# A change to a kernel

A Trainium2 kernel in raw Bass. Each change is traced through the code before it is run; then its result is given, and at the end why.

## The kernel

This version passes the check below. Parts that the changes do not touch are left out, as marked.

~~~python
from contextlib import ExitStack
from dataclasses import dataclass
import numpy as np
import concourse.bass as bass
import concourse.mybir as mybir
F32, BF16, I32 = mybir.dt.float32, mybir.dt.bfloat16, mybir.dt.int32
U32 = mybir.dt.uint32
ALU, ACT, AX = mybir.AluOpType, mybir.ActivationFunctionType, mybir.AxisListType
B, T, D, S2 = 4, 512, 256, 1601
N = B * T
H, HD = 16, 16
NE, FF = 8, 1024
P = 128
TT = T // P
NT = N // P
DC = D // P
FC = FF // P
KT = -(-S2 // P)
# ... lines 19 to 22 left out
CHUNKS = [(c, min(512, S2 - c)) for c in range(0, S2, 512)]
DMA = 16
class Signal:
    def __init__(self, kn, name, step):
        self.sem = kn.ctx.enter_context(kn.nc.semaphore(name))
        self.step, self.base = step, 0
    def at(self, n):
        return self.base + n * self.step
    def close(self, n):
        self.base += n * self.step
class Kernel:
    def __init__(self, nc, ctx):
        self.nc, self.ctx = nc, ctx
        self.n_names, self.semas = 0, {}
        self.own = {}
    def sbuf(self, ctx, name, shape, dt=F32):
        self.n_names += 1
        return ctx.enter_context(self.nc.sbuf_tensor(f"{name}_{self.n_names}", shape, dt))
    def psum(self, ctx, name, shape, dt=F32):
        self.n_names += 1
        return ctx.enter_context(self.nc.psum_tensor(f"{name}_{self.n_names}", shape, dt))
    def sema(self, name, step=1):
        if name not in self.semas:
            self.semas[name] = Signal(self, name, step)
        return self.semas[name]
    def settle(self, eng, name, instruction):
        own = self.sema(name)
        instruction.then_inc(own.sem, 1)
        own.close(1)
        eng.wait_ge(own.sem, own.base)
        return own.base
    def fence(self, *ends):
        nc = self.nc
        for sem, value in ends:
# ... lines 57 to 78 left out
    dve, (_, n_pow, n_x, n_turned, n_kept) = kn.nc.vector, norm_signals(kn, of)
# ... lines 80 to 87 left out
    pe, (_, _, n_x, n_turned, n_kept) = kn.nc.tensor, norm_signals(kn, of)
# ... lines 89 to 98 left out
    act, (_, _, _, n_turned, n_kept) = kn.nc.scalar, norm_signals(kn, of)
# ... lines 100 to 104 left out
def norm_close(kn, of):
    for s, n in zip(norm_signals(kn, of), (1, 1, NT, NT, NT)):
# ... lines 107 to 113 stand in the diff
        self.vb = sb("p_vb", [P, 2, 4, D])
        if in_parts:
            self.ks = sb("p_ks", [P, self.RING, 3, 512], BF16)
        if rope is not None:
# ... lines 118 to 135 stand in the diff
                    s += 1
                c["end"] = s
                self.chunks.append(c)
                part.append(c)
            self.parts.append(part)
        self.n, self.n_keys = s, k
        self.keys = [x for c in self.chunks for x in c["keys"]]
        self.loaded = 0
    def ended(self, part):
        return self.parts[part][-1]["end"]
    def keys_of(self, part):
        return [x for c in self.parts[part] for x in c["keys"]]
def prepare_weights_sp(kn, p):
    sp, p_w = kn.nc.sync, kn.sema("p_w", DMA)
    sp.dma_start(p.wk[:], p.w["wk"].rearrange("(c p) n -> p c n", p=P)).then_inc(p_w.sem, DMA)
    sp.dma_start(p.bk[:], p.w["bk"]).then_inc(p_w.sem, DMA)
    sp.dma_start(p.wv[:], p.w["wv"].rearrange("(c p) n -> p c n", p=P)).then_inc(p_w.sem, DMA)
# ... lines 153 to 157 left out
    sp, p_full = kn.nc.sync, kn.sema("p_full")
    for c in p.chunks[p.loaded:upto]:
        f, (c0, n) = c["i"] % 4, CHUNKS[c["n_c"]]
        arrived = kn.sema(f"p_ctx{f}", DMA)
# ... lines 162 to 166 left out
def prepare_sp(kn, p, part):
    sp = kn.nc.sync
    def store(x):
        split, kept = kn.sema("p_split_" + x["by"]), kn.sema(f"p_k{x['k'] % p.RING}", DMA)
        sp.wait_ge(split.sem, split.at(x["n"] + 1))
        c0, n = x["c0"], x["cols"]
        sp.dma_start(kn.dram["kready"][x["b"], :, P * x["j"]:P * x["j"] + P, c0:c0 + n].rearrange("a p k -> p a k"),
                     p.ks[:, x["k"] % p.RING, :, 0:n]).then_inc(kept.sem, DMA)
# ... lines 175 to 181 stand in the diff
                    store(held.pop(0))
    for x in held:
# ... lines 184 to 186 left out
    many = len(p.slots)
    pe.wait_ge(p_w.sem, p_w.at(3))
    for c in p.parts[part]:
        f, (c0, n) = c["i"] % 4, CHUNKS[c["n_c"]]
        arrived = kn.sema(f"p_ctx{f}", DMA)
# ... lines 192 to 208 left out
def prepare_act(kn, p, part):
    act, p_full, p_free, p_w = kn.nc.scalar, kn.sema("p_full"), kn.sema("p_free"), kn.sema("p_w", DMA)
    values = kn.dram["values"]
    many = len(p.slots)
    act.wait_ge(p_w.sem, p_w.at(3))
    for c in p.parts[part]:
        c0, n = CHUNKS[c["n_c"]]
        for x in c["keys"]:
# ... lines 217 to 219 left out
            act.wait_ge(p_full.sem, p_full.at(s + 1))
# ... lines 221 to 235 stand in the diff
        kept = kn.sema(f"p_v{f}", DMA)
# ... lines 237 to 244 left out
def prepare_split(kn, p, pieces, eng, name):
    if not pieces:
        return
    own = name + "_own"
    p_free, done = kn.sema("p_free"), kn.sema("p_split_" + name)
    for x in pieces:
        if x["by"] != name:
            continue
        f, c0, n = x["k"] % p.RING, x["c0"], x["cols"]
        src = o = p.kf[:, f, 0:n]
        eng.wait_ge(p_free.sem, p_free.at(x["s"] + 1))
        if p.rope is not None:
# ... lines 257 to 263 stand in the diff
        split3(kn, eng, own, kn.cst["ones"][:, 0:1].to_broadcast([P, n]), o, src, [p.ks[:, f, k, 0:n] for k in range(3)],
               p.rope is None).then_inc(done.sem, 1)
def prepare_close(kn, p):
# ... lines 267 to 273 left out
    for f in range(4):
        kn.sema(f"p_ctx{f}", DMA).close(n // 4)
    names = []
    for k in range(p.RING):
        many = len(range(k, p.n_keys, p.RING))
# ... lines 279 to 285 stand in the diff
    return [(kn.sema(n).sem, kn.sema(n).base) for n in names]
RUNS = ((0, 0, 3), (3, 1, 2), (5, 2, 1))
R_MASK = 16 * 6
R_MAX = R_MASK + 1
R_ALL = R_MAX + 3
HG = 4
NG = H // HG
QC = T // P
VW = HD + 1
VG = HG * VW + 32 - VW
# ... lines 296 to 301 stand in the diff
    b: int = 0
# ... lines 303 to 308 left out
    what: str = ""
# ... lines 310 to 315 stand in the diff
        self.set_of = {}
        self.units, self.count = [], {}
        self.lead = 8 if mask else 12
        self.lay_out()
    def next(self, name, by=1):
        n = self.count.get(name, 0)
        self.count[name] = n + by
        return n
    def add(self, kind, **f):
        u = Unit(kind, **f)
# ... lines 326 to 333 stand in the diff
            u.s = self.next("s")
        elif kind in ("max", "turn", "sum", "norm", "out", "bias"):
            u.m = self.next("m")
        if kind in ("pv", "turn", "sum", "norm", "take", "peak"):
            u.n = self.next(kind)
        self.units.append(u)
        return u
# ... lines 341 to 349 left out
    def project(self, b, engines, what):
        self.add("begin", b=b, what=what)
        for n_c in range(len(CHUNKS) if what != "q" else 0):
            for c in range(DC if "k" in what else 0):
                self.split("k", b, c, n_c, engines)
                yield
            c0, n = CHUNKS[n_c]
            for k in range(c0 // P, -(-(c0 + n) // P)) if "v" in what and not self.ready else ():
                self.add("v", b=b, k=k, j=n_c, last=k == -(-(c0 + n) // P) - 1)
                yield
            self.add("chunk", b=b, k=n_c, what=what)
        for c in range(DC if "q" in what else 0):
            self.split("q", b, c, 0, engines)
# ... lines 363 to 369 stand in the diff
    def chain(self, *gens):
        for g in gens:
            yield from g
    def normalise(self, g, b):
        self.add("sum", b=b, g=g)
        yield
        self.add("norm", b=b, g=g)
        yield
# ... lines 378 to 381 left out
    def attend(self, g, b, *work):
        given = [0] * len(work)
        for k in range(KT):
            for j in range(HG):
                self.add("s2", b=b, g=g, k=k, j=j)
                n = HG * k + j
                for a, (gen, steps, first, last) in enumerate(work):
                    while n >= first and given[a] * (last - first + 1) < steps * (n - first + 1):
                        given[a] += 1
                        next(gen, None)
            if self.late:
                self.add("pv", **self.late.pop())
            self.late.append(dict(b=b, g=g, k=k))
# ... lines 395 to 397 left out
    def lay_out(self):
        lead, self.late = self.lead, []
# ... lines 400 to 413 stand in the diff
        for n, _ in enumerate(self.maxima(0, 0)):
            if n % 2:
                next(v, None)
        for _ in v:
# ... lines 418 to 435 left out
        peaks = (self.chain(self.maxima(2, B - 1, lead), self.maxima(3, B - 1)), MAX_STEPS, 0, JOBS - 1)
# ... lines 437 to 442 left out
    def lay_out_ready(self):
# ... lines 444 to 453 left out
        for _ in self.maxima(0, 0):
# ... lines 455 to 458 left out
        peaks = (self.chain(self.maxima(1, 0), self.maxima(2, 0, 0, lead)), MAX_STEPS + lead, 0, JOBS - 1)
        last = ()
# ... lines 461 to 478 stand in the diff
        for u in reversed(self.units):
            if u.kind == kind and all(v == {"b": u.b, "g": u.g, "k": u.k, "j": u.j}[n] for n, v in f.items()):
                return u
        return None
def head_attention(kn, w, gate, scale, rope, mask, ready, setup):
    nc = kn.nc
    plan = Plan(rope is not None, mask is not None, ready)
    ctx = ExitStack()
    with ctx:
        sb = lambda name, shape, dt=F32: kn.sbuf(ctx, name, shape, dt)
        a = HeadBuffers()
        a.w, a.gate, a.scale, a.rope, a.mask, a.plan, a.ready = w, gate, scale, rope, mask, plan, ready
        a.setup = setup
        a.wq = sb("wq", [P, DC, D])
        if not ready:
            a.wk, a.wv = (sb(n, [P, DC, D]) for n in ("wk", "wv"))
            ctxb = sb("ctxb", [P, 2, DC, 512])
# ... lines 496 to 502 stand in the diff
        kf = sb("kf", [P, 2, 512])
        kr = sb("kr", [P, 2, 512])
        ks = sb("ks", [P, 2, 3, 512], BF16)
        a.kaug = sb("kaug", [P, NG, HG, S2], BF16)
        a.qaug = sb("qaug", [P, NG, HG, T], BF16)
        a.v = sb("v", [P, KT, NG, VG])
        a.vn = sb("vn", [P, KT, NG, HG, HD])
        a.e_t = sb("e_t", [P, 2, HG, T])
# ... lines 511 to 523 left out
            a.fill = sb("fill", [R_ALL - R_MASK, S2], BF16)
        else:
            a.ctx_at = [ctxb[:, 0, :, :], ctxb[:, 1, :, :], a.e_t[:, 1, 0:2, :], a.e_t[:, 1, 2:4, :]]
# ... lines 527 to 536 stand in the diff
        a.xn = a.ot[:].rearrange("p g (a d) -> p (g a) d", d=D)[:, 0:4, :]
# ... lines 538 to 542 left out
        sig = kn.sema
# ... lines 544 to 558 left out
    def __init__(self):
        self.dmas = {}
def head_dma_counts(a, name):
    a.dmas[name] = a.dmas.get(name, 0) + 1
    return a.dmas[name]
def head_sp(kn, a):
    nc, sp, w, plan = kn.nc, kn.nc.sync, a.w, a.plan
# ... lines 566 to 574 stand in the diff
    a.ctx_of, a.arrived, a.stored_of = {}, {}, {}
# ... lines 576 to 581 left out
        if u.kind in ("k", "v"):
            n_c = u.k if u.kind == "k" else u.j
            kv_units[u.b, n_c] = u
    def context(b, n_c, f):
        c0, n = CHUNKS[n_c]
        if ctx_until[f] is not None:
            sp.wait_ge(s_full.sem, s_full.at(ctx_until[f] + 1))
        sp.dma_start(a.ctx_at[f][:, :, 0:n],
                     w["ctxT"][b, :, c0:c0 + n].rearrange("(c p) n -> p c n", p=P)).then_inc(cd[f].sem, DMA)
        a.ctx_of[b, n_c] = (f, n_of(f"ctx{f}"))
        ctx_until[f] = kv_units[b, n_c].s
# ... lines 593 to 616 stand in the diff
                for n_c in range(2):
                    context(u.b, n_c, (n_c + 1) % 2)
            for by, n in set(a.arrived.values()):
                sp.wait_ge(sig(by, DMA).sem, sig(by, DMA).at(n))
# ... lines 621 to 623 left out
        elif u.kind in ("q", "k"):
            c0, n = CHUNKS[u.k] if u.kind == "k" else (0, T)
            dst = w["kparts"] if u.kind == "k" else w["qparts"]
            sp.wait_ge(split[u.by].sem, split[u.by].at(u.n + 1))
# ... lines 628 to 640 stand in the diff
                read = plan.find("s2", b=u.b - 1, g=u.g, k=KT - 1, j=HG - 1).s
# ... lines 642 to 663 left out
def head_ready_sp(kn, a, n_of):
    sp, w, plan, sig = kn.nc.sync, a.w, a.plan, kn.sema
    rope = a.rope is not None
    s_full, m_free, td, ld, rows, filled = sig("s_full"), sig("m_free"), sig("td", DMA), sig("ld", DMA), sig("rows", DMA), sig("filled")
# ... lines 668 to 677 stand in the diff
                     values[b, 0:KW[-1], KT - 1, :]).then_inc(vl.sem, DMA)
        n_of("vl")
        n_of("vl")
    for u in plan.units:
        if u.kind == "begin" and u.b == 0:
            for t, src in ((a.wq, row(w["wq"])), (a.bq, w["bq"])) + (((a.wqr, row(w["wqr"])), (a.bqr, w["bqr"])) if rope else ()):
# ... lines 684 to 690 stand in the diff
                sp.dma_start(t[r:r + h, :, :, :].rearrange("p g j n -> p (g j) n"),
                             a.fill[0:h, 0:n].rearrange("p (a n) -> p a n", a=1).to_broadcast([h, H, n])).then_inc(rows.sem, DMA)
                n_of("rows")
        elif u.kind == "loads":
# ... lines 695 to 713 stand in the diff
# ... lines 714 to 751 left out
def head_split(kn, a, u, eng, name):
    own = name + "_own"
    s_free, done = kn.sema("s_free"), kn.sema("split_" + name)
    stored = kn.sema(f"stored{u.f}", DMA)
    n = CHUNKS[u.k][1] if u.kind == "k" else T
# ... lines 757 to 768 stand in the diff
    before = a.stored_of[u.kind, u.b, u.k, u.j][1] - 1
    if before:
        eng.wait_ge(stored.sem, stored.at(before))
    split3(kn, eng, own, kn.cst["ones"][:, 0:1].to_broadcast([P, n]), o, src, [ks[:, k, 0:n] for k in range(3)],
           a.rope is None and not live).then_inc(done.sem, 1)
def head_pool(kn, a):
    pool, plan = kn.nc.gpsimd, a.plan
    filled, r_full, m_full, m_free = (kn.sema(n) for n in ("filled", "r_full", "m_full", "m_free"))
# ... lines 777 to 784 left out
    pool.memset(a.nm[:], 0.0).then_inc(filled.sem, 1)
    if not a.ready:
# ... lines 787 to 793 stand in the diff
# ... lines 794 to 803 left out
def head_dve(kn, a):
    dve, plan = kn.nc.vector, a.plan
    m_full, m_free, r_full, nm_full = (kn.sema(n) for n in ("m_full", "m_free", "r_full", "nm_full"))
    ld, td, filled, b_scaled = kn.sema("ld", DMA), kn.sema("td", DMA), kn.sema("filled"), kn.sema("b_scaled")
    bv_made, x_done = kn.sema("bv_made"), kn.sema("x_done")
    x, cst = kn.x, kn.cst
    units = lambda kind: [u for u in plan.units if u.kind == kind]
    turns, outs = units("turn"), units("out")
    ld_q = kn.sema("ld_q", DMA)
    if not a.ready:
        setup_dve(kn)
    else:
        dve.wait_ge(ld_q.sem, ld_q.at(a.dmas["ld_q"]))
# ... lines 817 to 819 left out
# ... lines 820 to 826 stand in the diff
                i = norm_tile_dve(kn, a.stats, n)
            norm_stats_dve(kn, "n", a.stats, i)
            dve.wait_ge(ld_q.sem, ld_q.at(a.dmas["ld_q"]))
            dve.tensor_scalar(a.bq[:], a.bq[:], a.scale, None, ALU.mult).then_inc(b_scaled.sem, 1)
# ... lines 831 to 833 left out
        elif u.kind == "bias":
            dve.wait_ge(ld.sem, ld.at(a.dmas["ld"]))
            for g in range(NG):
                i = dve.tensor_scalar(a.bvr[:, g, :], cst["ones"][:], a.bva[:, g:g + 1], None, ALU.mult)
            i.then_inc(bv_made.sem, 1)
            dve.wait_ge(m_full.sem, m_full.at(u.m + 1))
            dve.tensor_tensor(a.bob[:], a.m_slot[u.m % 2][:, 0:D], a.bob[:], ALU.add).then_inc(m_free.sem, 1)
            dve.wait_ge(m_free.sem, m_free.at(u.m + 1))
            kn.settle(dve, "dve_own", dve.tensor_scalar(a.bob[:], a.bob[:], a.gate, None, ALU.mult))
        elif u.kind == "max":
            j, qc, half = u.k // (2 * QC), u.k // 2 % QC, u.k % 2
# ... lines 845 to 883 left out
def head_pe(kn, a):
    pe, plan, cst = kn.nc.tensor, a.plan, kn.cst
    s_full, s_free, m_full, m_free = (kn.sema(n) for n in ("s_full", "s_free", "m_full", "m_free"))
    pv_done, z_full, r_full, v_taken, nm_full = (kn.sema(n) for n in ("pv_done", "z_full", "r_full", "v_taken", "nm_full"))
    ld_k, ld, rows, td = (kn.sema(n, DMA) for n in ("ld_k", "ld", "rows", "td"))
    b_scaled, bv_made = kn.sema("b_scaled"), kn.sema("bv_made")
    rope = a.rope is not None
# ... lines 891 to 900 left out
        ident = kn.sema("ident", DMA)
        pe.wait_ge(ident.sem, ident.at(1))
        pe.wait_ge(ld_k.sem, ld_k.at(a.dmas["ld_k"]))
    for u in plan.units:
        if u.kind == "mask":
            mask_pe(kn, a)
        elif u.kind == "ln":
            ld_q = kn.sema("ld_q", DMA)
            if not a.ready:
                pe.wait_ge(s_free.sem, s_free.at(u.s))
# ... lines 911 to 917 stand in the diff
# ... lines 918 to 934 left out
            pe.wait_ge(ld.sem, ld.at(a.dmas["ld"]))
# ... lines 936 to 944 left out
                    pe.wait_ge(rows.sem, rows.at(a.dmas["rows"]))
# ... lines 946 to 961 left out
        elif u.kind == "bias":
            slot = take_m(u.m)
            pe.wait_ge(bv_made.sem, bv_made.at(1))
            for g in range(NG):
                m = pe.matmul(slot[:, 0:D], a.bvr[:, g, :], a.woa[:, g, :], start=g == 0, stop=g == NG - 1)
            m.then_inc(m_full.sem, 1)
# ... lines 968 to 1009 left out
def head_act(kn, a):
    act, plan = kn.nc.scalar, a.plan
    s_full, s_free, m_free, pv_done = (kn.sema(n) for n in ("s_full", "s_free", "m_free", "pv_done"))
    z_full, v_taken, b_scaled, filled = (kn.sema(n) for n in ("z_full", "v_taken", "b_scaled", "filled"))
    ld_k = kn.sema("ld_k", DMA)
# ... lines 1015 to 1031 stand in the diff
            bias = (a.bk,) if u.kind == "k" else ((a.bq, a.bqr) if rope else (a.bq,))
# ... lines 1033 to 1085 left out
        sb = lambda name, shape, dt=F32: kn.sbuf(ctx, name, shape, dt)
        a = WideBuffers()
        a.w, a.gate, a.scale = w, gate, 1.0 / D ** 0.5
        a.wq, a.wo = (sb(n, [P, DC, D]) for n in ("wq", "wo"))
        a.bq = sb("bq", [P, DC])
        a.bvb, a.bob = sb("bvb", [P, D]), sb("bob", [P, D])
# ... lines 1092 to 1094 left out
        a.e_t = sb("e_t", [P, 2, S2])
# ... lines 1096 to 1113 left out
    plan, t, y = [], 0, 0
# ... lines 1115 to 1137 left out
    a.plan, a.n_t = plan, t
    a.at = {p[:4]: p[4] for p in plan}
def wide_sp(kn, a):
    sp, w = kn.nc.sync, a.w
    ld = kn.sema("ld", DMA)
# ... lines 1143 to 1145 left out
        sp.dma_start(a.bq[:], w["bq"]).then_inc(ld.sem, DMA)
# ... lines 1147 to 1154 left out
        keys, values = kn.dram["keys"][b], kn.dram["values"][b]
# ... lines 1156 to 1160 left out
    ld, b_scaled, sc_full, peak, exped = (kn.sema("ld", DMA), kn.sema("b_scaled"), kn.sema("sc_full"),
                                          kn.sema("peak"), kn.sema("exped"))
# ... lines 1163 to 1166 left out
    for kind, b, qc, k0, n in a.plan:
        u, nth = qc % 2, b * QC + qc
# ... lines 1169 to 1191 left out
    pe, cst = kn.nc.tensor, kn.cst
    ld, b_scaled, sc_full, peak, exped = (kn.sema("ld", DMA), kn.sema("b_scaled"), kn.sema("sc_full"),
                                          kn.sema("peak"), kn.sema("exped"))
# ... lines 1195 to 1200 left out
    for kind, b, k, n_c, n in a.plan:
        nth = b * QC + k
# ... lines 1203 to 1255 left out
    for kind, b, k, n_c, n in a.plan:
        nth = b * QC + k
# ... lines 1258 to 1286 left out
QG = 4
QN = NT // QG
class QuantBuffers:
    pass
def quantised_linear(kn, weight, hadamard, gate, ahead, rope):
    ctx = ExitStack()
    with ctx:
        sb = lambda name, shape, dt=F32: kn.sbuf(ctx, name, shape, dt)
# ... lines 1295 to 1302 left out
        a.sc = sb("sc", [P, 2, 4, QG])
# ... lines 1304 to 1312 stand in the diff
        a.slots = [s[:] for s in a.t_slot + a.y_slot]
# ... lines 1314 to 1322 left out
        kn.sema("ld", DMA).close(2)
# ... lines 1324 to 1327 left out
def quant_sp(kn, a):
    sp, ld, zeroed = kn.nc.sync, kn.sema("ld", DMA), kn.sema("zeroed", DMA)
# ... lines 1330 to 1334 left out
    for part in range(len(a.p.parts)):
        prepare_sp(kn, a.p, part)
        for n in range(min(XTILES, 6 * part), min(XTILES, 6 * part + 6)):
# ... lines 1338 to 1347 stand in the diff
        pool.wait_ge(levels.sem, levels.at(i + 1))
        if i >= 2:
# ... lines 1350 to 1364 stand in the diff
    ld, wq_made, h_free, levels = kn.sema("ld", DMA), kn.sema("wq_made"), kn.sema("h_free"), kn.sema("levels")
# ... lines 1366 to 1402 left out
    split = lambda part: prepare_split(kn, a.p, a.p.keys_of(part), dve, "dve")
# ... lines 1404 to 1422 left out
    pe, cst = kn.nc.tensor, kn.cst
    ld, wq_made, xc_made, xq_made = kn.sema("ld", DMA), kn.sema("wq_made"), kn.sema("xc_made"), kn.sema("xq_made")
# ... lines 1425 to 1516 left out
def experts(kn, w, gate, kind, ahead):
    ctx = ExitStack()
    with ctx:
        sb = lambda name, shape, dt=F32: kn.sbuf(ctx, name, shape, dt)
        a = ExpertBuffers()
        a.w, a.gate, a.kind, a.gated = w, gate, kind, kind == "selu"
# ... lines 1523 to 1547 left out
        a.h_slot = [kn.psum(ctx, f"h{i}", [P, FC * P]) for i in range(2)]
        a.y_slot = [kn.psum(ctx, f"y{i}", [P, 512]) for i in range(2)]
# ... lines 1550 to 1556 stand in the diff
            a.next_stats = sb("next_stats", [P, NT, 6])
        a.xn_part = a.hT[:, 0, :, :].rearrange("p f n -> p (f n)").rearrange("p (g d) -> p g d", d=D)
        a.dmas = {}
# ... lines 1560 to 1577 left out
    a.dmas[name] = a.dmas.get(name, 0) + 1
# ... lines 1579 to 1582 left out
    sp, w = kn.nc.sync, a.w
# ... lines 1584 to 1611 left out
    def load(m):
        if m >= 2:
            sp.wait_ge(t_full.sem, t_full.at(m - 1))
        sp.dma_start(a.xt[:, m % 2, :], kn.dram["xs"][P * m:P * m + P, :]).then_inc(xl[m % 2].sem, DMA)
        expert_dma(a, f"xl{m % 2}")
    def store(m):
        sp.wait_ge(y_free.sem, y_free.at(a.first + m + 1))
        sp.dma_start(kn.dram["ys"][P * m:P * m + P, :], a.y[:, m % 2, :]).then_inc(yl[m % 2].sem, DMA)
        expert_dma(a, f"yl{m % 2}")
# ... lines 1621 to 1669 left out
    dve, cst, x, own = kn.nc.vector, kn.cst, kn.x, "dve_own"
    kind, K, KN = a.kind, a.K, a.K * NT
# ... lines 1672 to 1758 left out
        c0, step = 0, 1
# ... lines 1760 to 1821 left out
    pe, cst = kn.nc.tensor, kn.cst
# ... lines 1823 to 1894 left out
def experts_act(kn, a):
    act, kind = kn.nc.scalar, a.kind
# ... lines 1897 to 1938 left out
    if a.p:
# ... lines 1940 to 1958 stand in the diff
    dve.memset(cst["ones"][:], 1.0)
    dve.memset(cst["mhalf"][:], -0.5).then_inc(ready.sem, 1)
    dve.wait_ge(ident.sem, ident.at(1))
    dve.tensor_copy(cst["identb"][:], cst["ident"][:])
def mask_dve(kn, a):
    dve, cst, own = kn.nc.vector, kn.cst, "dve_own"
    mask, row_made, tanh = kn.sema("mask", DMA), kn.sema("row_made"), kn.sema("tanh")
    dg_made, live_full, live_made = kn.sema("dg_made"), kn.sema("live_full"), kn.sema("live_made")
    dve.wait_ge(mask.sem, mask.at(1))
    off, any_ = a.off, a.any
    kn.settle(dve, own, dve.tensor_copy(off[:], a.mi[:]))
# ... lines 1970 to 1973 left out
    dve.tensor_copy(a.row, off[:]).then_inc(row_made.sem, 1)
    dve.tensor_scalar(a.dg[:], cst["ident"][0:B, 0:B], any_[:, 0:1], None, ALU.mult).then_inc(dg_made.sem, 1)
    dve.wait_ge(live_full.sem, live_full.at(1))
    dve.tensor_copy(kn.live[:], a.pv[:, 0:B]).then_inc(live_made.sem, 1)
    dve.wait_ge(tanh.sem, tanh.at(1))
def mask_sp(kn, a):
    sp, maskrow, row_made = kn.nc.sync, kn.sema("maskrow", DMA), kn.sema("row_made")
    sp.wait_ge(row_made.sem, row_made.at(1))
    sp.dma_start(kn.dram["maskrow"], a.row).then_inc(maskrow.sem, DMA)
def mask_pe(kn, a):
    pe, dg_made, live_full = kn.nc.tensor, kn.sema("dg_made"), kn.sema("live_full")
    pe.wait_ge(dg_made.sem, dg_made.at(1))
    pe.matmul(a.pv[:, 0:B], kn.cst["ones"][0:B, :], a.dg[:], start=True, stop=True).then_inc(live_full.sem, 1)
def setup_act(kn):
    act, gates, tanh = kn.nc.scalar, kn.sema("gates", DMA), kn.sema("tanh")
    act.wait_ge(gates.sem, gates.at(2))
    act.activation(kn.gates[:], kn.gates[:], ACT.Tanh).then_inc(tanh.sem, 1)
# ... lines 1991 to 1995 left out
def build(nc, a):
    with ExitStack() as ctx:
# ... lines 1998 to 2009 left out
        for layer in range(4):
# ... lines 2011 to 2014 left out
            ahead = dict(ctxT=a["ctxT"], **{n: a[f"L{layer + 1}_{n}"] for n in ("wk", "bk", "wv")}) if layer < 3 else None
            if layer == 0:
# ... lines 2017 to 2023 stand in the diff
            if layer == 0:
# ... lines 2025 to 2095 left out
~~~

## The check

Each version is built for the chip and then run in the instruction-level simulator with its race detector on. The run must end, and the outputs must be finite and agree with the reference within bounds. A version can fail by a data race, a semaphore race, a deadlock, NaN or inf, wrong values, a read of memory that it has not written, or a refusal by the build. The simulator fills memory that was never written with NaN and refuses most reads of bytes that still belong to an earlier tile. The race detector takes semaphore waits and drains, with what follows from them, as order. Queue order serves between TensorE's matmuls and transposes, except in the row-tile case below; on another engine it does not order a compute instruction's write after an earlier compute instruction's read, whatever the distance. It also counts as data races, when nothing orders them, two engines on one PSUM bank and 32-partition quadrant, reads included; two matmuls from different row tiles of one tiling mode into one bank and quadrant; and two Pool instructions in which different Q7 cores both read or both write the same 16 partitions, the cores being counted from each operand's start partition. A wait on an engine's compute instruction covers its earlier compute instructions. Most reads of SBUF or PSUM bytes last written under another tensor's name are refused, padding included.

## Change 1, to the kernel above

~~~diff
--- before.py
+++ after.py
@@ -107,7 +107,7 @@
         s.close(n)
 class Prepared:
     RING = 4
-    def __init__(self, kn, sb, w, slots, in_parts, rope, plan):
+    def __init__(self, kn, sb, w, slots, order, in_parts, rope, plan):
         self.w, self.slots, self.in_parts, self.rope = w, slots, in_parts, rope
         self.wk, self.wv, self.bk = sb("p_wk", [P, DC, D]), sb("p_wv", [P, DC, D]), sb("p_bk", [P, DC])
         self.at, self.kf = sb("p_ctx", [P, 4, DC, 512]), sb("p_kf", [P, self.RING, 512])
@@ -118,18 +118,23 @@
             self.kr = sb("p_kr", [P, self.RING, 512])
             self.turn = sb("p_turn", [P, 2, S2])
         self.chunks, self.splits, s, k = [], dict(pool=0, dve=0), 0, 0
+        self.swaps = [0] * self.RING
         self.parts = []
         for count, engines in plan:
             part = []
             for _ in range(count):
                 i = len(self.chunks)
-                b, n_c = divmod(i, len(CHUNKS))
+                nth, n_c = divmod(i, len(CHUNKS))
+                b = order[nth]
                 c0, n = CHUNKS[n_c]
                 c = dict(b=b, n_c=n_c, i=i, keys=[], values=[])
                 for j in range(DC):
-                    by = engines[k % len(engines)]
-                    c["keys"].append(dict(j=j, s=s, k=k, by=by, n=self.splits[by], b=b, c0=c0, cols=n))
-                    self.splits[by] += 1
+                    by = engines[k % len(engines)] if b in in_parts else ""
+                    c["keys"].append(dict(j=j, s=s, k=k, by=by, n=self.splits.get(by, 0), b=b, c0=c0, cols=n))
+                    if by:
+                        self.splits[by] += 1
+                        self.swaps[k % self.RING] += 1
+                    c["keys"][-1]["swap"] = self.swaps[k % self.RING]
                     s, k = s + 1, k + 1
                 for t in range(c0 // P, -(-(c0 + n) // P)):
                     c["values"].append((t, s))
@@ -175,7 +180,7 @@
     held = []
     for c in p.parts[part]:
         prepare_load_sp(kn, p, min(c["i"] + 4, len(p.chunks)))
-        if p.in_parts:
+        if c["b"] in p.in_parts:
             for x in c["keys"]:
                 held.append(x)
                 if len(held) > 2:
@@ -221,15 +226,15 @@
             if k >= p.RING:
                 act.wait_ge(kept.sem, kept.at(k // p.RING))
             i = act.activation(p.kf[:, f, 0:n], slot[:, 0:n], ACT.Identity, bias=p.bk[:, j:j + 1])
-            if p.in_parts and p.rope is None:
+            if x["by"] and p.rope is None:
                 i = act.activation(p.ks[:, f, 0, 0:n], slot[:, 0:n], ACT.Identity, bias=p.bk[:, j:j + 1])
             i.then_inc(p_free.sem, 1)
-            if p.rope is not None:
+            if x["by"] and p.rope is not None:
                 swapped = kn.sema(f"p_sw{f}", DMA)
                 act.wait_ge(p_free.sem, p_free.at(s + 1))
                 for r in (0, P // 2):
                     act.dma_start(p.kr[r:r + P // 2, f, 0:n], p.kf[P // 2 - r:P - r, f, 0:n]).then_inc(swapped.sem, DMA)
-            if not p.in_parts:
+            if not x["by"]:
                 act.wait_ge(p_free.sem, p_free.at(s + 1))
                 act.dma_start(kn.dram["keys"][c["b"], P * j:P * j + P, c0:c0 + n], p.kf[:, f, 0:n]).then_inc(kept.sem, DMA)
         f = c["i"] % 2
@@ -257,7 +262,7 @@
             swapped, p_rope = kn.sema(f"p_sw{f}", DMA), kn.sema("p_rope", DMA)
             o = p.kr[:, f, 0:n]
             eng.wait_ge(p_rope.sem, p_rope.at(1))
-            eng.wait_ge(swapped.sem, swapped.at(2 * (x["k"] // p.RING + 1)))
+            eng.wait_ge(swapped.sem, swapped.at(2 * x["swap"]))
             eng.tensor_tensor(src, src, p.turn[:, 0, c0:c0 + n], ALU.mult)
             kn.settle(eng, own, eng.tensor_tensor(o, o, p.turn[:, 1, c0:c0 + n], ALU.mult))
             kn.settle(eng, own, eng.tensor_tensor(src, src, o, ALU.add))
@@ -279,7 +284,7 @@
         kn.sema(f"p_k{k}", DMA).close(many)
         names.append(f"p_k{k}")
         if p.rope is not None:
-            kn.sema(f"p_sw{k}", DMA).close(2 * many)
+            kn.sema(f"p_sw{k}", DMA).close(2 * p.swaps[k])
     for k in range(2):
         kn.sema(f"p_v{k}", DMA).close(n // 2)
         names.append(f"p_v{k}")
@@ -296,6 +301,7 @@
 PIECE = 400
 JOBS = HG * KT
 MAX_STEPS = 2 * HG * QC + 2
+READY = (0, 1)
 @dataclass
 class Unit:
     kind: str
@@ -310,6 +316,7 @@
     by: str = ""
     f: int = 0
     last: bool = False
+    at: int = -1
 class Plan:
     def __init__(self, rope, mask, ready):
         self.rope, self.mask, self.ready = rope, mask, ready
@@ -326,8 +333,11 @@
         if kind == "ln":
             u.s = self.count.get("s", 0)
         if kind in ("q", "k"):
-            u.s = self.next("s", 2 if self.rope else 1)
+            if kind == "q" or not self.ready:
+                u.s = self.next("s", 2 if self.rope else 1)
             u.n = self.next("split_" + u.by)
+            if kind == "k" and self.ready:
+                u.at = self.next(f"kl{u.f}")
             u.before = self.set_of.get(u.f)
             self.set_of[u.f] = u
         elif kind in ("v", "s2"):
@@ -363,7 +373,7 @@
             yield
     def split(self, kind, b, c, n_c, engines):
         n = self.next("split")
-        self.add(kind, b=b, j=c, k=n_c, by=engines[n % len(engines)], f=n % (3 if n < 10 and not self.ready else 2))
+        self.add(kind, b=b, j=c, k=n_c, by=engines[n % len(engines)], f=n % (4 if n < 10 and not self.ready else 2))
     def then(self, kind, **f):
         self.add(kind, **f)
         yield
@@ -400,14 +410,16 @@
         if self.ready:
             self.lay_out_ready()
             return
-        for _ in self.project(0, ("pool", "dve"), "k"):
-            pass
+        self.add("mask")
+        for n, _ in enumerate(self.project(0, ("pool", "dve", "pool", "dve", "pool", "pool", "pool", "pool"), "k")):
+            if n == 3:
+                self.add("stats")
         self.add("ln")
         self.add("fetch", b=0, g=0, what="k", k=1, by="kd0")
         for _ in self.project(0, ("dve",), "q"):
             pass
         self.add("fetch", b=0, g=0, what="q", k=NG, by="qd")
-        self.add("mask")
+        self.add("loads")
         for g in range(1, NG):
             self.add("fetch", b=0, g=g, what="k", k=1, by=f"kd{g}")
         v = self.project(0, (), "v")
@@ -461,18 +473,25 @@
         for b in range(B):
             on = b + 1 < B
             queries = [(self.project(b + 1, ("pool",), "q"), 3, 8, 24)] if on else []
-            self.attend(0, b, peaks, *last, *queries)
+            keys = [self.loaded(b + 2)] if self.rope and b + 2 < B and b + 2 not in READY else []
+            given = (len(CHUNKS) * DC // 4, 14, 48)
+            self.attend(0, b, peaks, *last, *queries, *((k, *given) for k in keys))
             after = self.chain(self.maxima(2, b, lead), self.maxima(3, b),
                                *((self.maxima(0, b + 1), self.maxima(1, b + 1), self.maxima(2, b + 1, 0, lead)) if on else ()))
             peaks = (after, MAX_STEPS, 0, JOBS - 1)
             for g in range(1, NG):
                 renew = [self.renew(g - 1, b + 1)] if on else []
-                self.attend(g, b, peaks, *renew, (self.normalise(g - 1, b), 2, 2 * HG, JOBS - 1))
+                self.attend(g, b, peaks, *renew, *((k, *given) for k in keys), (self.normalise(g - 1, b), 2, 2 * HG, JOBS - 1))
             last = (self.renew(NG - 1, b + 1), (self.chain(self.normalise(NG - 1, b), self.output(b)), 2 + TT + 1, 2 * HG, JOBS - 1))
         self.finish()
         for gen in (self.normalise(NG - 1, B - 1), self.output(B - 1)):
             for _ in gen:
                 pass
+    def loaded(self, b):
+        for n_c in range(len(CHUNKS)):
+            for c in range(DC):
+                self.split("k", b, c, n_c, ("pool",))
+                yield
     def renew(self, g, b):
         return self.chain(*(self.then(k, b=b, g=g, what="kq", k=1, by=f"kd{g}") for k in ("fetch", "take"))), 2, 6, 28
     def find(self, kind, **f):
@@ -496,7 +515,7 @@
         a.bq, a.bk = sb("bq", [P, DC]), sb("bk", [P, DC])
         if rope is not None:
             a.wqr, a.bqr = sb("wqr", [P, DC, D]), sb("bqr", [P, DC])
-            a.turn = sb("turn", [P, 2, T])
+            a.turn, a.turn_k = sb("turn", [P, 2, T]), sb("turn_k", [P, 2, S2])
         a.woa = sb("woa", [P, NG, D])
         a.bva = sb("bva", [P, NG])
         a.bob = sb("bob", [P, D])
@@ -527,10 +546,11 @@
             a.fill = a.vn[:].rearrange("p k g j d -> p (k g j d)").bitcast(BF16)
             a.mi, a.off, a.any = sb("mi", [B, S2], I32), sb("off", [B, S2]), sb("any", [B, 1])
             a.row, a.dg = a.mi[:].bitcast(BF16)[:, 0:S2], sb("dg", [B, B])
-            third = a.fill[:, 2 * S2:2 * S2 + 3 * 512].rearrange("p (a n) -> p a n", a=3)
+            more = a.fill[:, 2 * S2:2 * S2 + 6 * 512].rearrange("p (f a n) -> p f a n", f=2, a=3)
         a.split_at = [(kf[:, f, :], kr[:, f, :], ks[:, f, :, :]) for f in range(2)]
         if not ready:
-            a.split_at.append((a.e_t[:, 0, 0, :], a.e_t[:, 0, 1, :], third[:, :, :]))
+            for f in range(2):
+                a.split_at.append((a.e_t[:, 0, 2 * f, :], a.e_t[:, 0, 2 * f + 1, :], more[:, f, :, :]))
         a.v_ones = a.v[:, :, :, 0:HG * VW].rearrange("p k g (j c) -> p k g j c", c=VW)
         a.slots = [s[:] for s in a.s_slot]
         a.stats = a.z[:, 0:6 * NT].rearrange("p (n k) -> p n k", k=6)
@@ -566,9 +586,9 @@
     sig = kn.sema
     rope = a.rope is not None
     s_full, m_free, td = sig("s_full"), sig("m_free"), sig("td", DMA)
-    ld_k, ld_q, ld, rows, filled = sig("ld_k", DMA), sig("ld_q", DMA), sig("ld", DMA), sig("rows", DMA), sig("filled")
+    ld_k, ld = sig("ld_k", DMA), sig("ld", DMA)
     cd = [sig(f"ctx{f}", DMA) for f in range(4)]
-    stored = [sig(f"stored{f}", DMA) for f in range(3)]
+    stored = [sig(f"stored{f}", DMA) for f in range(4)]
     split = {n: sig("split_" + n) for n in ("pool", "dve")}
     row = lambda t: t.rearrange("(c p) n -> p c n", p=P)
     n_of = lambda name: head_dma_counts(a, name)
@@ -593,24 +613,9 @@
     for t, src in ((a.wk, row(w["wk"])), (a.bk, w["bk"])):
         sp.dma_start(t[:], src).then_inc(ld_k.sem, DMA)
         n_of("ld_k")
-    for n_c in range(2):
+    for n_c in range(4):
         context(0, n_c, n_c)
-    setup_first_sp(kn, a)
-    for n_c in range(2, 4):
-        context(0, n_c, n_c)
-    for t, src in ((a.wq, row(w["wq"])), (a.bq, w["bq"])):
-        sp.dma_start(t[:], src).then_inc(ld_q.sem, DMA)
-        n_of("ld_q")
-    spread = lambda t: t.rearrange("p (a n) -> p a n", a=1).to_broadcast([t.shape[0], H, t.shape[1]])
-    sp.wait_ge(filled.sem, filled.at(1))
-    for t, r, h, src in ((a.kaug, R_MAX, R_ALL - R_MAX, a.fill[0:R_ALL - R_MAX, 0:S2]), (a.qaug, R_MASK, 1, a.fill[0:1, 0:T]),
-                         (a.kaug, R_MASK, 1, a.fill[0:1, S2:2 * S2])):
-        sp.dma_start(t[r:r + h, :, :, :].rearrange("p g j n -> p (g j) n"), spread(src)).then_inc(rows.sem, DMA)
-        n_of("rows")
-    for t, src in ((a.wv, row(w["wv"])), (a.woa, w["woa"]), (a.bva, w["bva"]),
-                   (a.bob, w["bo"].rearrange("(a n) -> a n", a=1).to_broadcast([P, D]))):
-        sp.dma_start(t[:], src).then_inc(ld.sem, DMA)
-        n_of("ld")
+    a.dmas["ld_q"], a.dmas["ld"], a.dmas["rows"] = 2, 4, 3
     for at, u in enumerate(plan.units):
         if u.kind == "begin":
             if u.b:
@@ -628,13 +633,14 @@
             sp.dma_start(dst[:, P * u.j:P * u.j + P, c0:c0 + n].rearrange("a p k -> p a k"),
                          a.split_at[u.f][2][:, :, 0:n]).then_inc(stored[u.f].sem, DMA)
             a.stored_of[u.kind, u.b, u.k, u.j] = (u.f, n_of(f"stored{u.f}"))
-        elif u.kind == "mask":
-            setup_rest_sp(kn, a)
-        elif u.kind == "bias":
+        elif u.kind == "loads":
             mask_sp(kn, a)
+            for t, src in ((a.wv, row(w["wv"])), (a.woa, w["woa"]), (a.bva, w["bva"]),
+                           (a.bob, w["bo"].rearrange("(a n) -> a n", a=1).to_broadcast([P, D]))):
+                sp.dma_start(t[:], src).then_inc(ld.sem, DMA)
         elif u.kind == "fetch":
             by = sig(u.by, DMA)
-            for f in range(3):
+            for f in range(4):
                 if a.dmas.get(f"stored{f}"):
                     sp.wait_ge(stored[f].sem, stored[f].at(a.dmas[f"stored{f}"]))
             if u.b:
@@ -668,10 +674,29 @@
     split = {n: sig("split_" + n) for n in ("pool", "dve")}
     stored = [sig(f"stored{f}", DMA) for f in range(2)]
     v_taken, vl, tables, ld_q = sig("v_taken"), sig("vl", DMA), sig("tables", DMA), sig("ld_q", DMA)
+    tables_k = sig("tables_k", DMA)
     values, keys, queries = kn.dram["values"], kn.dram["kready"], kn.dram["qready"]
     row = lambda t: t.rearrange("(c p) n -> p c n", p=P)
     piece = lambda t: t.rearrange("(c t h i) k -> c t i h k", c=DC, t=2, h=H // DC)
-    n_stored = 0
+    splits = [x for x in plan.units if x.kind in ("q", "k")]
+    held = []
+    def store():
+        if held:
+            x = held.pop()
+            (c0, n), to = (CHUNKS[x.k], keys) if x.kind == "k" else ((0, T), queries)
+            sp.wait_ge(split[x.by].sem, split[x.by].at(x.n + 1))
+            sp.dma_start(to[x.b, :, P * x.j:P * x.j + P, c0:c0 + n].rearrange("a p k -> p a k"),
+                         a.split_at[x.f][2][:, :, 0:n]).then_inc(stored[x.f].sem, DMA)
+            a.stored_of[x.kind, x.b, x.k, x.j] = (x.f, n_of(f"stored{x.f}"))
+    def load(x):
+        arrived, (c0, n) = sig(f"kl{x.f}", DMA), CHUNKS[x.k]
+        kf, kr, _ = a.split_at[x.f]
+        src = kn.dram["keys"][x.b, P * x.j:P * x.j + P, c0:c0 + n]
+        sp.dma_start(kf[:, 0:n], src).then_inc(arrived.sem, DMA)
+        for r in (0, P // 2):
+            sp.dma_start(kr[r:r + P // 2, 0:n], src[P // 2 - r:P - r, :]).then_inc(arrived.sem, DMA)
+        for _ in range(3):
+            n_of(f"kl{x.f}")
     def values_of(b):
         sp.dma_start(a.vn[:, 0:KT - 1, :, :, :].rearrange("p k g j d -> p k (g j d)"), values[b, :, 0:KT - 1, :]).then_inc(vl.sem, DMA)
         sp.dma_start(a.vn[0:KW[-1], KT - 1, :, :, :].rearrange("p g j d -> p (g j d)"),
@@ -684,7 +709,7 @@
                 sp.dma_start(t[:], src).then_inc(ld_q.sem, DMA)
                 n_of("ld_q")
             if rope:
-                sp.dma_start(a.turn[:], a.rope[:, :, 0:T]).then_inc(tables.sem, DMA)
+                sp.dma_start(a.turn[:], a.rope[0][:, :, 0:T]).then_inc(tables.sem, DMA)
                 n_of("tables")
             sp.wait_ge(filled.sem, filled.at(1))
             for t, r, h, n in ((a.kaug, R_MAX, R_ALL - R_MAX, S2), (a.qaug, R_MASK, 1, T)):
@@ -695,19 +720,25 @@
             for t, src in ((a.woa, w["woa"]), (a.bva, w["bva"]), (a.bob, w["bo"].rearrange("(a n) -> a n", a=1).to_broadcast([P, D]))):
                 sp.dma_start(t[:], src).then_inc(ld.sem, DMA)
                 n_of("ld")
+            if rope:
+                sp.dma_start(a.turn_k[:], a.rope[1]).then_inc(tables_k.sem, DMA)
+                n_of("tables_k")
             sp.wait_ge(filled.sem, filled.at(2))
             values_of(0)
-        elif u.kind == "q":
-            sp.wait_ge(split[u.by].sem, split[u.by].at(u.n + 1))
-            sp.dma_start(queries[u.b, :, P * u.j:P * u.j + P, :].rearrange("a p k -> p a k"),
-                         a.split_at[u.f][2][:, :, 0:T]).then_inc(stored[u.f].sem, DMA)
-            a.stored_of["q", u.b, 0, u.j] = (u.f, n_of(f"stored{u.f}"))
-            n_stored += 1
+        elif u.kind in ("q", "k"):
+            store()
+            held.append(u)
+            after = splits[splits.index(u) + 1:][0:1]
+            for x in after:
+                if x.kind == "k":
+                    load(x)
         elif u.kind == "fetch":
             by = sig(u.by, DMA)
             if "q" in u.what:
+                store()
                 for f in range(2):
-                    sp.wait_ge(stored[f].sem, stored[f].at(u.b + 1))
+                    last = max(n for (_, b, *_), (at, n) in a.stored_of.items() if b == u.b and at == f)
+                    sp.wait_ge(stored[f].sem, stored[f].at(last))
             if u.b:
                 read = plan.find("s2", b=u.b - 1, g=u.g, k=KT - 1, j=HG - 1).s
                 sp.wait_ge(s_full.sem, s_full.at(read + 1))
@@ -757,12 +788,19 @@
     kf, kr, ks = a.split_at[u.f]
     src, o = kf[:, 0:n], kr[:, 0:n]
     live = a.mask is not None and u.kind == "q"
-    eng.wait_ge(s_free.sem, s_free.at(u.s + (2 if a.rope is not None else 1)))
+    if a.ready and u.kind == "k":
+        arrived, tables = kn.sema(f"kl{u.f}", DMA), kn.sema("tables_k", DMA)
+        eng.wait_ge(arrived.sem, arrived.at(3 * (u.at + 1)))
+        c0 = CHUNKS[u.k][0]
+        table = a.turn_k[:, :, c0:c0 + n]
+    else:
+        eng.wait_ge(s_free.sem, s_free.at(u.s + (2 if a.rope is not None else 1)))
+        if a.rope is not None:
+            tables, table = kn.sema("tables", DMA), a.turn[:, :, 0:n]
     if a.rope is not None:
-        tables = kn.sema("tables", DMA)
         eng.wait_ge(tables.sem, tables.at(1))
-        eng.tensor_tensor(src, src, a.turn[:, 0, 0:n], ALU.mult)
-        kn.settle(eng, own, eng.tensor_tensor(o, o, a.turn[:, 1, 0:n], ALU.mult))
+        eng.tensor_tensor(src, src, table[:, 0, :], ALU.mult)
+        kn.settle(eng, own, eng.tensor_tensor(o, o, table[:, 1, :], ALU.mult))
         kn.settle(eng, own, eng.tensor_tensor(src, src, o, ALU.add))
     if live:
         kn.settle(eng, own, eng.tensor_tensor(src, src, a.mask[1][:, u.b:u.b + 1].to_broadcast([P, n]), ALU.mult))
@@ -787,7 +825,7 @@
         ready = kn.sema("set")
         pool.wait_ge(ready.sem, ready.at(1))
     for u in plan.units:
-        if u.kind == "ln" and not a.ready:
+        if u.kind == "stats":
             norm_pool(kn, "n")
         elif u.kind in ("q", "k") and u.by == "pool":
             head_split(kn, a, u, pool, "pool")
@@ -820,7 +858,7 @@
     for u in plan.units:
         if u.kind in ("q", "k") and u.by == "dve":
             head_split(kn, a, u, dve, "dve")
-        elif u.kind == "ln" and not a.ready:
+        elif u.kind == "stats":
             loaded = kn.sema("x_loaded", DMA)
             dve.wait_ge(loaded.sem, loaded.at(1))
             for n in range(NT):
@@ -911,7 +949,7 @@
                 norm_pe(kn, "n", a.slots, a.xn)
             pe.wait_ge(ld_q.sem, ld_q.at(a.dmas["ld_q"]))
             pe.wait_ge(b_scaled.sem, b_scaled.at(1))
-        elif u.kind in ("q", "k"):
+        elif u.kind == "q" or u.kind == "k" and not a.ready:
             n = CHUNKS[u.k][1] if u.kind == "k" else T
             if u.kind == "k":
                 f, k = a.ctx_of[u.b, u.k]
@@ -1015,17 +1053,17 @@
     rope = a.rope is not None
     norms = [x for x in plan.units if x.kind == "norm"]
     if not a.ready:
+        first_loads_act(kn, a)
         act.wait_ge(ld_k.sem, ld_k.at(a.dmas["ld_k"]))
         act.wait_ge(filled.sem, filled.at(2))
     for u in plan.units:
-        if u.kind == "mask":
-            setup_act(kn)
-        elif u.kind == "ln":
+        if u.kind == "ln":
             if not a.ready:
+                setup_act(kn)
                 norm_act(kn, "n", a.slots)
             act.wait_ge(filled.sem, filled.at(2))
             act.wait_ge(b_scaled.sem, b_scaled.at(1))
-        elif u.kind in ("q", "k"):
+        elif u.kind == "q" or u.kind == "k" and not a.ready:
             n = CHUNKS[u.k][1] if u.kind == "k" else T
             kf, kr, ks = a.split_at[u.f]
             mul = 1.0 if u.kind == "k" else a.scale
@@ -1304,9 +1342,8 @@
         a.stats = sb("stats", [P, NT, 6])
         a.h_slot = [kn.psum(ctx, "h", [P, QG * D])]
         a.p_slot = [kn.psum(ctx, f"p{i}", [P, 512]) for i in range(2)]
-        both = ("pool", "dve")
-        a.p = Prepared(kn, sb, ahead, [s[:] for s in a.p_slot], True, rope,
-                       ((1, ("pool",)), (1, ("pool",)), *((1, both) for _ in range(7)), (4, both), (3, both)))
+        a.p = Prepared(kn, sb, ahead, [s[:] for s in a.p_slot], (2, 0, 3, 1), READY, rope,
+                       (*((1, ("dve",)) for _ in range(9)), (3, ("dve",)), (4, ("dve",))))
         a.t_slot = [kn.psum(ctx, f"t{i}", [P, 2 * D]) for i in range(2)]
         a.y_slot = [kn.psum(ctx, f"y{i}", [P, 2 * D]) for i in range(2)]
         a.zero = sb("zero", [P, D])
@@ -1338,10 +1375,7 @@
             sp.dma_start(kn.dram["xs"][P * n:P * n + P, :], a.zero[:]).then_inc(zeroed.sem, DMA)
 def quant_pool(kn, a):
     pool, levels, xq_made, t_full = kn.nc.gpsimd, kn.sema("levels"), kn.sema("xq_made"), kn.sema("t_full")
-    split = lambda part: prepare_split(kn, a.p, a.p.keys_of(part), pool, "pool")
     norm_pool(kn, "n")
-    split(0)
-    split(1)
     for i in range(QN):
         u = i % 2
         q, h = a.t1[:, u, :, :], a.xh[:, u, :, :]
@@ -1350,15 +1384,7 @@
             pool.wait_ge(t_full.sem, t_full.at(DC + 2 * (i - 1)))
         kn.settle(pool, "pool_own", pool.tensor_tensor(q, q, h, ALU.subtract))
         pool.tensor_tensor(a.xq[:, u, :, :], q, h, ALU.add).then_inc(xq_made.sem, 1)
-        if i == 0:
-            split(2)
-        elif i < QN - 1:
-            split(2 * i + 1)
-            split(2 * i + 2)
-    for part in (7, 8, 9):
-        split(part)
     norm_pool(kn, "c")
-    split(10)
 def quant_dve(kn, a):
     dve, x, own = kn.nc.vector, kn.x, "dve_own"
     POS, NEG, ROUND = 7.0, 8.0, 1.5 * 2.0 ** 23
@@ -1550,7 +1576,8 @@
         a.slots = [s[:] for s in a.bank + a.y_slot]
         a.p = None
         if ahead:
-            a.p = Prepared(kn, sb, ahead, [s[:, 512 * i:512 * i + 512] for s in a.h_slot for i in range(2)], kind == "relu", None,
+            a.p = Prepared(kn, sb, ahead, [s[:, 512 * i:512 * i + 512] for s in a.h_slot for i in range(2)], range(B),
+                           range(B) if kind == "relu" else (), None,
                            ((2, ("pool",)), (5, ("dve",)), (5, ("dve",)), (4, ("dve",))))
         a.stats = a.y[:, 0, 0:6 * NT].rearrange("p (n k) -> p n k", k=6)
         if ahead:
@@ -1940,19 +1967,26 @@
         prepare_act(kn, a.p, 2)
         norm_act(kn, "c", a.slots)
         prepare_act(kn, a.p, 3)
-def setup_first_sp(kn, a):
-    sp, ident, loaded = kn.nc.sync, kn.sema("ident", DMA), kn.sema("x_loaded", DMA)
-    sp.dma_start(kn.cst["ident"][:], a.setup["ident"]).then_inc(ident.sem, DMA)
-    sp.dma_start(kn.x[:], a.setup["x"].rearrange("b (t p) d -> p (b t) d", p=P)).then_inc(loaded.sem, DMA)
-def setup_rest_sp(kn, a):
-    sp, const, mask, gates = kn.nc.sync, kn.sema("const", DMA), kn.sema("mask", DMA), kn.sema("gates", DMA)
-    sp.dma_start(a.mi[:], a.setup["mask"].rearrange("b x y k -> (b x y) k")).then_inc(mask.sem, DMA)
+def first_loads_act(kn, a):
+    act, w = kn.nc.scalar, a.w
+    ident, loaded, const, mask, gates = (kn.sema(n, DMA) for n in ("ident", "x_loaded", "const", "mask", "gates"))
+    ld_q, rows, filled = kn.sema("ld_q", DMA), kn.sema("rows", DMA), kn.sema("filled")
+    spread = lambda t: t.rearrange("p (a n) -> p a n", a=1).to_broadcast([t.shape[0], H, t.shape[1]])
+    act.dma_start(kn.cst["ident"][:], a.setup["ident"]).then_inc(ident.sem, DMA)
+    act.dma_start(a.mi[:], a.setup["mask"].rearrange("b x y k -> (b x y) k")).then_inc(mask.sem, DMA)
+    act.dma_start(kn.x[:], a.setup["x"].rearrange("b (t p) d -> p (b t) d", p=P)).then_inc(loaded.sem, DMA)
+    act.dma_start(a.wq[:], w["wq"].rearrange("(c p) n -> p c n", p=P)).then_inc(ld_q.sem, DMA)
+    act.dma_start(a.bq[:], w["bq"]).then_inc(ld_q.sem, DMA)
     with kn.nc.allow_non_contiguous_dma("8 numbers"):
         for k, n in enumerate(("g_xattn", "g_ffn")):
-            sp.dma_start(kn.gates[:, 4 * k:4 * k + 4],
-                         a.setup[n].rearrange("(a n) -> a n", a=1).to_broadcast([P, 4])).then_inc(gates.sem, DMA)
+            act.dma_start(kn.gates[:, 4 * k:4 * k + 4],
+                          a.setup[n].rearrange("(a n) -> a n", a=1).to_broadcast([P, 4])).then_inc(gates.sem, DMA)
+    act.wait_ge(filled.sem, filled.at(1))
+    for t, r, h, src in ((a.kaug, R_MAX, R_ALL - R_MAX, a.fill[0:R_ALL - R_MAX, 0:S2]), (a.qaug, R_MASK, 1, a.fill[0:1, 0:T]),
+                         (a.kaug, R_MASK, 1, a.fill[0:1, S2:2 * S2])):
+        act.dma_start(t[r:r + h, :, :, :].rearrange("p g j n -> p (g j) n"), spread(src)).then_inc(rows.sem, DMA)
     for n in ("sel", "tri", "iota_e", "aside", "starts"):
-        sp.dma_start(kn.cst[n][:], a.setup[n]).then_inc(const.sem, DMA)
+        act.dma_start(kn.cst[n][:], a.setup[n]).then_inc(const.sem, DMA)
 def setup_dve(kn):
     dve, cst = kn.nc.vector, kn.cst
     ident, ready = kn.sema("ident", DMA), kn.sema("set")
@@ -2017,7 +2051,7 @@
                 ahead |= dict(wk=a["L1_wkp"], bk=a["L1_bkp"])
             g_x, g_f = kn.gates[:, layer:layer + 1], kn.gates[:, 4 + layer:5 + layer]
             if layer < 3:
-                head_attention(kn, w, g_x, 1 / 16 if layer == 2 else 1 / 4, a["rope"] if layer == 1 else None,
+                head_attention(kn, w, g_x, 1 / 16 if layer == 2 else 1 / 4, (a["rope"], a["ropep"]) if layer == 1 else None,
                                (kn.dram["maskrow"], kn.live) if layer else None, layer > 0, a)
             else:
                 wide_attention(kn, w, g_x)
~~~

### Trace

1. Hunks in order:
 - `Prepared`: takes a batch `order`; raw batches get `by=""`; `swaps` counts per ring slot.
 - `prepare_sp`, `prepare_act`, `prepare_split`, `prepare_close`: split or raw is chosen per key. They touch `p_k`, `p_sw`, `kf`, `kr`, and the DRAM tensors `keys` and `kready`.
 - `Plan`: `READY`, `Unit.at`, `kl{f}`; four split slots for n < 10 in layer 0; `mask` becomes the first unit, with new units `stats` and `loads`; `loaded` adds rope k units.
 - `head_attention`: `turn_k` (12808 bytes); two extra slots in `e_t[:,0]` and `fill`.
 - `head_sp`: setup loads removed, contexts 0 to 3 issued together, `stored3` added.
 - `head_ready_sp`: `held`, `load`, `tables_k`.
 - `head_split`: a loaded key waits on `kl{f}` and `tables_k`.
 - pool and DVE: norm work moves to `stats`. PE skips ready k units.
 - `head_act`: `first_loads_act` comes first; `setup_act` moves from `mask` to `ln`.
 - quant: the pool splits are gone, the plan is DVE only.
 - experts and build: arguments.

2. Prepared ring. The order (2,0,3,1) gives chunks 0-3 to batch 2 (raw), 4-7 to batch 0, 8-11 to batch 3 (raw) and 12-15 to batch 1. The parts are nine of one chunk, then 3, then 4, which makes 16 chunks and 11 parts as before. Splits fall in parts 4-7 and 10, all of which had DVE keys before. Each key gives one `p_k{k%4}` completion, raw or split, and `kept.at(k // p.RING)` precedes reuse. Keys 8-15 and 24-31 give each ring slot four swaps; `swap` runs 1..4 and the close is 2*4. In part 10, key 28 waits for the store of key 24; SP makes that store when key 27 or earlier is appended (at key 26, `len(held) > 2`). This closes.

3. Can the ready plan put both q splits of a batch on one slot, leaving `max(...)` empty? Queries (3, 8, 24): steps fall at n = 8, then 17 < 3(n-7) at n = 13, then 19. Keys (2, 14, 48): n = 14, then 35 < 2(n-13) at n = 31, then 70 < 2(n-13) at n = 49. The order is q, q, k, k, k, then three k in the next group and two k in the one after, so 10 splits for b = 0 and 1 and 2 otherwise. Both numbers are even, so the q units always take f = 0 and f = 1. Closed.

4. `load(x)` overwrites `kf`/`kr` of the slot of split x-2. At unit x-1, `store()` first pops x-2 and executes `sp.wait_ge(split[x.by].sem, ...)`, so those reads are over. Three DMAs raise `kl{f}` and the pool waits for `3 * (u.at + 1)`; the next load of that slot comes only after the split is done. `stored[f]` has one DMA in flight at a time, because the splitter waits `stored.at(before)`, so the Trainium skill's DMA warning about two in-flight transfers sharing a semaphore is not met. The last held unit is flushed by the `"q" in u.what` fetch. The half-swapped reads `src[P // 2 - r:P - r, :]` match the ACT swap of the prepared path. Closed.

5. Space. `fill` in layer 0 is 13*256 fp32 = 6656 bf16; 2*1601 + 6*512 = 6274 fits. Layer 1 gains 12808 bytes of `turn_k`. Against layer 0, layer 1 has mainly `wqr` 2048, `turn` 4096, `turn_k` 12808 and `fill` 3202, together 22154. Layer 0 has instead mainly `ctxb` 8192, `wk`/`wv` 4096 and `mi`/`off` 12808, together 25096. From printed buffers, layer 1 needs no more than layer 0.

6. Layer 0 extra slots. Slots 2 and 3 use `e_t[:, 0, 0..3]`; contexts 2 and 3 use `e_t[:, 1, ...]`, which is disjoint. Each fetch waits on all four `stored{f}` before keys arrive, so exponentials written to `e_t` come later. Closed.

7. Layer 0 start, by engine. The plan is now: mask; k splits n = 0..7 with engines pool, dve, pool, dve, pool, pool, pool, pool; `stats` after the fourth; then `ln`. The slot is n % 4.
 - ACT: `first_loads_act(kn, a)` issues `ident`, the mask, x, wq, bq and gates, waits `filled.at(1)` from the pool, then issues rows and constants. No wait on DVE there.
 - DVE: `setup_dve` waits `ident`, which ACT issued, and raises `set`. The first unit is `mask`. Its DVE branch is in left-out lines; `mask_dve` produces `dg_made` for `mask_pe`, which PE runs at that same unit, and the DVE code outside the loop printed here has no call.
 - PE: `mask_pe` waits `dg_made`, then raises `live_full`. DVE gets past that wait.

8. What ends `mask_dve`? The line is `dve.wait_ge(tanh.sem, tanh.at(1))`, unchanged by the diff. The only increment of `tanh` is in `setup_act`: `act.activation(kn.gates[:], kn.gates[:], ACT.Tanh).then_inc(tanh.sem, 1)`. Before the change ACT ran it at the `mask` unit, the same place as DVE. Now ACT's `mask` branch is gone and `setup_act(kn)` runs under `if u.kind == "ln"`, after all eight k units.

9. Can ACT reach `ln` while DVE stands at `mask`? ACT writes `kf` of slot n % 4 for n = 0, 1, 2, 3 freely. Unit n = 4 reuses slot 0, whose last user n = 0 is split by pool, so it can proceed. Unit n = 5 reuses slot 1, whose last user n = 1 has `by="dve"`. `u.before = self.set_of.get(u.f)` records that predecessor; the ACT wait itself lies in left-out lines, but overwriting a slot whose split has not read it would otherwise be a race. DVE reaches `head_split` for n = 1 only after leaving `mask_dve`. So ACT at n = 5 waits for `split_dve` of n = 1, DVE waits for `tanh`, and `tanh` is behind ACT's n = 5.

10. Could another path break the ring? Pool cannot do n = 1, because `u.by == "pool"` filters it. `tanh` has base 0 in layer 0, so `at(1)` is not already met. Gates arriving early does not help, since only the activation increments. PE can go ahead only by its PSUM slots and adds nothing to either semaphore. The cycle does not depend on timing.

11. Remaining: at `stats`, DVE and pool work on the norm before ACT's `norm_act`. It is never reached by DVE, so it is second to step 9. `a.dmas["ld_q"], a.dmas["ld"], a.dmas["rows"] = 2, 4, 3` match the 2, 4 and 3 DMAs issued.

12. Weighing: the prepared keys, loads, slots and space close by the lines cited. The moved Tanh against the moved mask unit forms a cycle ACT n = 5 → DVE split n = 1 → `tanh` → ACT `ln`, certain on every schedule if ACT guards slot reuse. The remaining doubt is the left-out DVE and ACT branches. The forecast is a hang in layer 0.

Verdict before the run: it deadlocks (chance of passing: 9 in 100).

### Result

The version deadlocked.

~~~text
DeadlockException: Deadlock detected!
simulate(): machine quiescent with 6 timeline(s) still parked — deadlock:
  Core 0: ACT waits for DVE, DVE waits for ACT.
  Core 0: ACT is stuck at I-7531 (EventSemaphore, just before kernel.py:1078): split_dve (Sem114) is 0 and must be >= 1. DVE I-850 (TensorTensor, kernel.py:782) would add 1, but comes 3 instructions after I-845, where DVE is stuck; 5 more instructions would add to it.
  Core 0: DVE is stuck at I-845 (EventSemaphore, just before kernel.py:780): tanh (Sem140) is 0 and must be >= 1. ACT I-7546 (Activation, kernel.py:2024) would add 1, but comes 9 instructions after I-7531, where ACT is stuck.
  Core 0: PE is stuck at I-2417 (EventSemaphore, just before kernel.py:95): s_free (Sem126) is 5 and must be >= 8. ACT I-7534 (Activation, kernel.py:1084) would add 1, but comes 2 instructions after I-7531, where ACT is stuck; 2606 more instructions would add to it.
  Core 0: PL is stuck at I-539 (TensorTensor, kernel.py:77): n_var (Sem128) is 0 and must be >= 1. DVE I-892 (TensorScalarPtr, kernel.py:72) would add 1, but comes 39 instructions after I-845, where DVE is stuck; 4 more instructions would add to it.
  Core 0: SP is stuck at I-58 (DMACopy, kernel.py:633): split_dve (Sem114) is 0 and must be >= 1. DVE I-850 (TensorTensor, kernel.py:782) would add 1, but comes 3 instructions after I-845, where DVE is stuck; 5 more instructions would add to it.
~~~

## Trying a fix

Steps 8 and 9 of the trace found this ring: DVE I-845 lacks `tanh`, ACT I-7531 lacks `split_dve`; PE, PL and SP queue behind them. DVE needs Tanh only before `a.gate`, so the wait belongs in `bias`, layer 0 only; `setup_act` stays at `ln`.

~~~diff
--- before.py
+++ after.py
@@ -878,4 +878,7 @@
             dve.tensor_tensor(a.bob[:], a.m_slot[u.m % 2][:, 0:D], a.bob[:], ALU.add).then_inc(m_free.sem, 1)
             dve.wait_ge(m_free.sem, m_free.at(u.m + 1))
+            if not a.ready:
+                tanh = kn.sema("tanh")
+                dve.wait_ge(tanh.sem, tanh.at(1))
             kn.settle(dve, "dve_own", dve.tensor_scalar(a.bob[:], a.bob[:], a.gate, None, ALU.mult))
         elif u.kind == "max":
@@ -1997,5 +2000,5 @@
 def mask_dve(kn, a):
     dve, cst, own = kn.nc.vector, kn.cst, "dve_own"
-    mask, row_made, tanh = kn.sema("mask", DMA), kn.sema("row_made"), kn.sema("tanh")
+    mask, row_made = kn.sema("mask", DMA), kn.sema("row_made")
     dg_made, live_full, live_made = kn.sema("dg_made"), kn.sema("live_full"), kn.sema("live_made")
     dve.wait_ge(mask.sem, mask.at(1))
@@ -2010,5 +2013,4 @@
     dve.wait_ge(live_full.sem, live_full.at(1))
     dve.tensor_copy(kn.live[:], a.pv[:, 0:B]).then_inc(live_made.sem, 1)
-    dve.wait_ge(tanh.sem, tanh.at(1))
 def mask_sp(kn, a):
     sp, maskrow, row_made = kn.nc.sync, kn.sema("maskrow", DMA), kn.sema("row_made")
~~~

DVE now leaves `mask` and makes splits 1 and 3, so ACT gets through n = 5 and 7 to `ln` and runs Tanh before DVE needs it at `bias`. The guard keeps later layers from waiting again. No space or count changes. An earlier DVE gate read in left-out lines would race, and the hang hid everything after the first units, including the loaded keys of layer 1; a pass is likelier than not. Chance of passing: 70 in 100.

The patched version failed with a data race.

~~~text
RaceCondition: Single-core race (core 0)
READ(sel_4) without proper synchronization with prior op WRITE(sel_4) that updates const to 16, but this READ only waited on const >= 0. The prior op is SDMA packets on HWDGE queue of Activation (qActDynamicHW) engines 0,1,2,3,4,5,6,7,8,9,10,11,12,13,14,15 (#10 on engine 0).
Prior Instruction I-7506 : ACT DMACopy out=[dt.float32@sel_4_set:[[128, 128], [1, 128]]] in=[dt.float32@in_sel_set:[[128, 128], [1, 128]]] queue=qActDynamicHW mode=Copy oob_is_err=True cce_op=AluOpType.bypass single_packet=False ant_dge_precooked=True  update:S[const]+=16
Current Instruction I-3021 :  PE Matmult wait:S[z_full]>=1 out=[dt.float32@m1_45_set:[[1024, 128], [1, 4]]] in=[dt.float32@sel_4_set:[[128, 128], [32, 4]], dt.float32@z_37_set:[[512, 128], [1, 128]]] start_tensor_calc=True stop_tensor_calc=True tile_size=(128, 128) tile_position=(0, 0) 
~~~

### A second try, on top of the first

The first fault is gone: the run is past the ring, and a race it hid now shows. PE matmul I-3021 reads `sel_4` after waiting only for `z_full`. The writer is ACT DMA I-7506, the first of five that raise `const` by 16, to 80; PE has counted none. Before the change `setup_rest_sp` issued them on SP, with fetches behind them whose counts likely covered them. `first_loads_act` issues them last on the ACT queue, so none of its earlier counts, such as `ld_q` and `rows`, covers them. PE must wait for all five, since each DMA finishes on its own. The `ln` branch in layer 0 precedes the score units, and later readers of `tri`, `iota_e`, `aside` and `starts` likely follow from PE's results.

~~~diff
--- before.py
+++ after.py
@@ -951,4 +951,6 @@
                 pe.wait_ge(s_free.sem, s_free.at(u.s))
                 norm_pe(kn, "n", a.slots, a.xn)
+                const = kn.sema("const", DMA)
+                pe.wait_ge(const.sem, const.at(5))
             pe.wait_ge(ld_q.sem, ld_q.at(a.dmas["ld_q"]))
             pe.wait_ge(b_scaled.sem, b_scaled.at(1))
~~~

PE's count of 80 orders all five loads before the `sel` matmul. No new ring arises: ACT issues them before its unit loop, and the only wait among them, `filled.at(1)`, comes from Pool and needs nothing of PE at `ln`. The count assumes that `const` still has base 0 here. A left-out reader on another engine before PE's results, or a fault in the loaded keys of layer 1, could still show. Chance of passing: 73 in 100.

The patched version passed the check.

The pass confirms both orders: Tanh before the multiply by `a.gate`, and all five constants before PE's later reads. It cures both faults and keeps the early `mask` unit and the ACT loads, though the patched version was not run on a chip. The wait at `ln` stands earlier than PE's reads need it; a wait just before the first `sel` matmul would be narrower. What covered `const` on SP, and who reads the gates earlier, were guesses at left-out lines.

## Why change 1 failed

Two rules from the code decide the case. A queue's later increment cannot pass its own blocked wait: before the change ACT ran `setup_act` at the `mask` unit, after the splits, so DVE's wait was met. A chip would hang too, since the Trainium skill names unsatisfiable semaphore waits as a cause of hangs.

The second rule is that issuing a DMA orders nothing for its reader. The reader needs the DMA's full count, or a later event that is ordered after that count. The SP queue went on to loads and fetches that PE's work waits for, which likely gave that order to the constants. As the last loads of `first_loads_act` they lost it. The five share one semaphore, so a smaller count would not tell which of them had landed.

The trace in hindsight. The forecast was right. Steps 8 and 9 decided it, naming ACT at n = 5, DVE at `tanh` and the split of n = 1. The recount agrees on 22154 and 25096 bytes, 6274 of 6656 elements, query steps at 8, 13 and 19, and four swaps per ring slot. Step 3 is wrong in a count: `on` is false for b = 3, so that batch's `attend` calls make no splits, not 2. Zero is even too, so its conclusion about the slots stands.

Step 7 rested on a left-out DVE branch for `mask`, and step 9 on a left-out ACT wait for slot reuse; the first message settles both. Step 7 also listed the constants on the ACT queue but did not ask which count their readers take, and step 11 named no such fault: the race on `sel` was missed, hidden by the hang. The closings of steps 2 to 4 on the ring and the ready plan were reached only by the patched version, whose pass supports them in the simulator.

To carry over. When a plan unit moves earlier on one engine while the code that increments its semaphore stays later on another, follow both queues between the two points. Look for any wait, such as one for the reuse of a slot, that leads back to the engine now blocked. When loads move to another queue, find for each one the wait that covers its readers, since a count that covered it on the old queue may not do so on the new one.
